# A change to a kernel

A Trainium2 kernel in Tile. Each change is traced through the code before it is run; then its result is given, and at the end why.

## The inputs

From the reference program:

~~~python
kernel_name = 'mk_conv_seq_d2_conv_nhwc256_a2aab9'
def setup_inputs(seed: int = 0):
    np.random.seed(seed)
    _w = jnp.asarray
    def _rec_inputs():
        import jax
        import jax.numpy as jnp
        _gk = jax.random.key(seed)
        x = -0.0002928 + 1 * jax.random.normal(jax.random.fold_in(_gk, 1), (4, 64, 64, 256), jnp.float32)
        return x
    x = _rec_inputs()
    def _L0_conv_setup():
        import jax, jax.numpy as jnp
        import numpy as np
        C = 256
        CQK = C // 8
        key = jax.random.key(seed)
        ks = jax.random.split(key, 8)
        B, H, W = (4, 64, 64)
        inputs = jax.random.normal(ks[0], (B, H, W, C), dtype=jnp.float32)
        s = 1.0 / np.sqrt(C)
        Wq = jax.random.normal(ks[1], (C, CQK), dtype=jnp.float32) * s
        bq = jnp.zeros((CQK,), dtype=jnp.float32)
        Wk = jax.random.normal(ks[2], (C, CQK), dtype=jnp.float32) * s
        bk = jnp.zeros((CQK,), dtype=jnp.float32)
        Wv = jax.random.normal(ks[3], (C, C), dtype=jnp.float32) * s
        bv = jnp.zeros((C,), dtype=jnp.float32)
        gamma = jnp.float32(0.7)
        return {'inputs': inputs, 'Wq': Wq, 'bq': bq, 'Wk': Wk, 'bk': bk, 'Wv': Wv, 'bv': bv, 'gamma': gamma}
    _L0_conv_all = _L0_conv_setup()
    _L0_conv_in = {k: v for k, v in _L0_conv_all.items() if k in ('Wq', 'bq', 'Wk', 'bk', 'Wv', 'bv', 'gamma', )}
    del _L0_conv_all
    def _L1_conv_setup():
        import jax, jax.numpy as jnp
        import numpy as np
        B, H, W, C = (4, 64, 64, 256)
        CQK, CV = (C // 8, C // 2)
        key = jax.random.key(seed)
        ks = jax.random.split(key, 5)
        s = lambda cin: 1.0 / np.sqrt(cin)
        return {'x': jax.random.normal(ks[0], (B, H, W, C), jnp.float32), 'Wf': jax.random.normal(ks[1], (C, CQK), jnp.float32) * s(C), 'bf': jnp.zeros((CQK,), jnp.float32), 'Wg': jax.random.normal(ks[2], (C, CQK), jnp.float32) * s(C), 'bg': jnp.zeros((CQK,), jnp.float32), 'Wh': jax.random.normal(ks[3], (C, CV), jnp.float32) * s(C), 'bh': jnp.zeros((CV,), jnp.float32), 'Wo': jax.random.normal(ks[4], (CV, C), jnp.float32) * s(CV), 'bo': jnp.zeros((C,), jnp.float32)}
    _L1_conv_all = _L1_conv_setup()
    _L1_conv_in = {k: v for k, v in _L1_conv_all.items() if k in ('Wf', 'bf', 'Wg', 'bg', 'Wh', 'bh', 'Wo', 'bo', )}
    del _L1_conv_all
    return {
        "x": x,
        "L0_conv_Wq": _L0_conv_in["Wq"],
        "L0_conv_bq": _L0_conv_in["bq"],
        "L0_conv_Wk": _L0_conv_in["Wk"],
        "L0_conv_bk": _L0_conv_in["bk"],
        "L0_conv_Wv": _L0_conv_in["Wv"],
        "L0_conv_bv": _L0_conv_in["bv"],
        "L0_conv_gamma": _L0_conv_in["gamma"],
        "L1_conv_Wf": _L1_conv_in["Wf"],
        "L1_conv_bf": _L1_conv_in["bf"],
        "L1_conv_Wg": _L1_conv_in["Wg"],
        "L1_conv_bg": _L1_conv_in["bg"],
        "L1_conv_Wh": _L1_conv_in["Wh"],
        "L1_conv_bh": _L1_conv_in["bh"],
        "L1_conv_Wo": _L1_conv_in["Wo"],
        "L1_conv_bo": _L1_conv_in["bo"],
    }
~~~

## The kernel

This version passes the check below. Parts that the changes do not touch are left out, as marked.

~~~python
from contextlib import ExitStack
import concourse.bass as bass
import concourse.tile as tile
from concourse import mybir
from concourse.masks import make_identity
from concourse._compat import with_exitstack
F32 = mybir.dt.float32
F32R = mybir.dt.float32r
I32 = mybir.dt.int32
AF = mybir.ActivationFunctionType
ALU = mybir.AluOpType
AX = mybir.AxisListType
P = 128
QB = 512
QB0 = 256
NT = QB // P
S = 32
DOWN = 2.0**-13
EPS = 2.0**-12
UP = 2.0**12
AHEAD = 3
OUT_AT = "5a 6b 11a 12b 13b 14b"
FIRST_OUT_AT = "2a 3a 5a 5b 5b 6b"
LATE_OUT_AT = "9b 10b 12b"
MOVED_AT = 1
KEEP, AHEAD_OF = 3, 1.0
Q_AHEAD = 6
VALUES_FROM = {7: 7 * 16 + 5, 6: 6 * 16 + 9}
VALUES_AT = [(0, ())] + [(2 * j - 2, (3, 7)) for j in range(1, 6)] + [(10, (1, 5, 9)), (13, (1, 5, 9))]
WIDE = 8
MANUAL_FROM = 8
SEEN_FROM, SEEN_EVERY = 17, 6
SPLIT1 = (0, 2, 4, 6, 8, 10, 12, 14)
MOVED_LAST = (2, 3, 4, 5, 6, 7, 8)
WHOLE_LAST = (12, 14)
MOVED_IMAGE = (2, 3, 5, 6, 8, 9, 11, 12)
MOVED_SUMS = (3, 5, 7, 9, 11, 14)
SUM_MIN, SUM_MAX, VALUE_MAX, GAMMA_MAX = 2.0**-64, 2.0**96, 2.0**16, 2.0**14
def general_path(tc, x, w0, w1, wo, bo, gamma, out):
    nc = tc.nc
    B, N, C = x.shape
    NCC, NB, NI = C // P, N // QB, N // (2 * P)
    D = w0[0].shape[1]
    CV = (w0[4].shape[1], w1[4].shape[1])
    with ExitStack() as ctx:
        const = ctx.enter_context(tc.tile_pool(name="g_const", bufs=1))
        data = ctx.enter_context(tc.tile_pool(name="g_data", bufs=1))
        work = ctx.enter_context(tc.tile_pool(name="g_work", bufs=2))
        ps_st = ctx.enter_context(tc.tile_pool(name="g_ps_st", bufs=2, space=bass.MemoryType.PSUM))
        ps_acc = ctx.enter_context(tc.tile_pool(name="g_ps_acc", bufs=1, space=bass.MemoryType.PSUM))
        ps_side = ctx.enter_context(tc.tile_pool(name="g_ps_side", bufs=2, space=bass.MemoryType.PSUM))
        ident = const.tile([P, P], F32, name="g_ident")
        make_identity(nc, ident)
        ones = const.tile([P, P], F32, name="g_ones")
        nc.vector.memset(ones, 1.0)
        sel = const.tile([P, P], F32, name="g_sel")
        nc.vector.memset(sel, 0.0)
# ... lines 58 to 60 left out
        for l, (q_w, q_b, k_w, k_b, v_w, v_b) in enumerate((w0, w1)):
# ... lines 62 to 64 left out
            ):
                w_sb = const.tile([P, NCC, P], F32, name=f"g_w{what}{l}")
                nc.vector.memset(w_sb, 0.0)
                b_sb = const.tile([P, 1], F32, name=f"g_b{what}{l}")
                nc.vector.memset(b_sb, 0.0)
                for g in (0, 64):
                    nc.vector.memset(b_sb[g + D : g + D + 1, :], extra)
                    nc.sync.dma_start(w_sb[:, :, g : g + D], w_dram.rearrange("(c p) d -> p c d", p=P))
                    nc.sync.dma_start(b_sb[g : g + D, :], b_dram.rearrange("(d o) -> d o", o=1))
                w_list.append(w_sb)
                b_list.append(b_sb)
            v_sb = const.tile([P, NCC, CV[l]], F32, name=f"g_wv{l}")
            nc.sync.dma_start(v_sb, v_w.rearrange("(c p) d -> p c d", p=P))
            wv.append(v_sb)
            vb_sb = const.tile([P, CV[l]], F32, name=f"g_bv{l}")
            nc.sync.dma_start(vb_sb, v_b.partition_broadcast(P))
            bv.append(vb_sb)
        wo_sb = const.tile([P, C], F32, name="g_wo")
        nc.sync.dma_start(wo_sb, wo)
        bo_sb = const.tile([P, C], F32, name="g_bo")
        nc.sync.dma_start(bo_sb, bo.partition_broadcast(P))
        gamma_sb = const.tile([P, 1], F32, name="g_gamma")
        nc.sync.dma_start(gamma_sb, gamma.partition_broadcast(P))
        def side_psum(name):
            return ps_side.tile([P, QB], F32, tag="g_side", name=name)
        with tc.For_i(0, B, 1, name="g_images") as b:
            xT = []
            for j in range(NB):
                x_nat = work.tile([P, NT, C], F32, tag="g_x_nat", name=f"g_x_nat_{j}")
                src = x[bass.ds(b, 1), j * QB : (j + 1) * QB, :].rearrange("b (t p) c -> p (b t) c", p=P)
                nc.sync.dma_start(x_nat, src)
                xT.append(data.tile([P, NCC, QB], F32, tag="g_xT", bufs=NB, name=f"g_xT_{j}"))
                for c in range(NCC):
                    ps = side_psum(f"g_psx_{j}_{c}")
                    for t in range(NT):
                        nc.tensor.transpose(ps[:, t * P : (t + 1) * P], x_nat[:, t, c * P : (c + 1) * P], ident)
                    nc.vector.tensor_copy(xT[j][:, c, :], ps)
            for l in range(2):
                q_t, k_t, v_t = [], [], []
                for j in range(NB):
                    for dst, w_sb, b_sb, what in ((q_t, wq[l], bq[l], "q"), (k_t, wk[l], bk[l], "k")):
                        dst.append(data.tile([P, QB], F32, tag=f"g_{what}", bufs=NB, name=f"g_{what}_{l}_{j}"))
                        ps = side_psum(f"g_ps{what}_{l}_{j}")
                        for c in range(NCC):
                            nc.tensor.matmul(ps, w_sb[:, c, :], xT[j][:, c, :], start=(c == 0), stop=(c == NCC - 1))
                        nc.scalar.activation(dst[j], ps, AF.Identity, bias=b_sb)
                    v_t.append(data.tile([P, NT, CV[l]], F32, tag=f"g_v{l}", bufs=NB, name=f"g_v_{l}_{j}"))
                    for t in range(NT):
                        ps = side_psum(f"g_psv_{l}_{j}_{t}")[:, : CV[l]]
                        for c in range(NCC):
                            tok = slice(t * P, (t + 1) * P)
                            nc.tensor.matmul(
                                ps, xT[j][:, c, tok], wv[l][:, c, :], start=(c == 0), stop=(c == NCC - 1)
                            )
                        nc.vector.tensor_add(v_t[j][:, t, :], ps, bv[l])
                for j in range(NB):
                    m8 = work.tile([P, NT, NB], F32, tag="g_m8", name=f"g_m8_{l}_{j}")
                    diag = work.tile([P, NT, P], F32, tag="g_diag", name=f"g_diag_{l}_{j}")
                    for t in range(NT):
# ... lines 124 to 130 left out
                        m = work.tile([P, 1], F32, tag="g_m", name=f"g_m_{l}_{j}_{t}")
# ... lines 132 to 136 left out
                    acc = ps_acc.tile([P, NCC, QB], F32, tag="g_acc", name=f"g_acc_{l}_{j}")
                    p_sum = work.tile([P, 2, QB], F32, tag="g_p_sum", name=f"g_p_sum_{l}_{j}")
                    for i in range(NI):
                        st = ps_st.tile([P, 2, QB], F32, tag="g_st", name=f"g_st_{l}_{j}_{i}")
# ... lines 141 to 147 left out
                        p = work.tile([P, 2, QB], F32, tag="g_p", name=f"g_p_{l}_{j}_{i}")
# ... lines 149 to 166 left out
                    r = work.tile([P, QB], F32, tag="g_r", name=f"g_r_{l}_{j}")
                    nc.vector.reciprocal(r, ps)
                    o_sb = work.tile([P, NCC, QB], F32, tag="g_o", name=f"g_o_{l}_{j}")
# ... lines 170 to 175 left out
                    y = work.tile([P, NT, C], F32, tag="g_y", name=f"g_y_{j}")
# ... lines 177 to 188 left out
def fast_path(ctx: ExitStack, tc: tile.TileContext, x, w0, w1, wo, bo, gamma, out, off):
    nc = tc.nc
    B, N, C = x.shape
    NCC = C // P
    NB = N // QB
    D = w0[0].shape[1]
    CV = (w0[4].shape[1], w1[4].shape[1])
    W = C + 2
    ROW = C + 4
    assert C == 2 * P and CV == (C, P) and D == 32 and N % QB == 0
    G = (4, 2)
    NQ = (N // QB0, N // QB)
    NI = (N // (G[0] * P), N // (G[1] * P))
    NS = QB0 // P
    NH = N // QB0
    split = [[l == 0 or i in SPLIT1 for i in range(NI[l])] for l in range(2)]
    V1 = NI[1] - sum(split[1])
    PER_LAYER = NQ[0] * NI[0]
    PER_IMAGE = 2 * PER_LAYER
    assert NQ[1] * NI[1] == PER_LAYER
    const = ctx.enter_context(tc.tile_pool(name="const", bufs=1))
    data = ctx.enter_context(tc.tile_pool(name="data", bufs=1))
    work = ctx.enter_context(tc.tile_pool(name="work", bufs=2))
    dram = ctx.enter_context(tc.tile_pool(name="dram", bufs=1, space=bass.MemoryType.DRAM))
    ps_main = ctx.enter_context(tc.tile_pool(name="ps_main", bufs=1, space=bass.MemoryType.PSUM))
    ps_side = ctx.enter_context(tc.tile_pool(name="ps_side", bufs=2, space=bass.MemoryType.PSUM))
    turned = {}
    def load_squares(key, tokens):
        t = work.tile([P, NCC, QB0], F32, tag="squares", bufs=2, name="squares_" + "_".join(map(str, key)))
        for c in range(NCC):
            for a in range(P // S):
                ch = c * P + a * S
                nc.sync.dma_start(
                    t[a * S : (a + 1) * S, c, :].rearrange("j (b i) -> j b i", i=S),
                    tokens[:, ch : ch + S].rearrange("(b j) i -> j b i", j=S),
                )
        turned[key] = t
    def load_half(b, h):
        if b < B and h < NH:
            load_squares((b, 0, h), x[b, h * QB0 : (h + 1) * QB0, :])
    rows = {}
    LEAD_BUFS = sum(split[1])
    LEAD = V1 // NS
    def load_first(h):
        if h < NH:
            tiles = []
            for n in range(h * NS, (h + 1) * NS):
                tiles.append(data.tile([P, C], F32, tag="v1", bufs=V1, name=f"x_nat_{n}"))
                nc.sync.dma_start(tiles[-1], x[0, n * P : (n + 1) * P, :])
            rows[0, 0, h] = (tiles, ident)
    ident = work.tile([P, NT, QB0], F32, tag="moved", bufs=1, name="ident")[:, 0, :P]
# ... lines 240 to 242 left out
    ident_dram = dram.tile([P, P], F32, name="ident_dram")
    nc.sync.dma_start(ident_dram, ident)
    ones = const.tile([P, 1], F32, name="ones")
    nc.vector.memset(ones, 1.0)
    quarters = const.tile([P, NT], F32, name="quarters")
# ... lines 248 to 250 left out
    inverse = const.tile([P, 2, N // P], F32, name="inverse")
    seen_v = const.tile([P, 2, NH], F32, name="seen_v")
    down = const.tile([P, 1], F32, name="down")
# ... lines 254 to 256 left out
    bv1 = const.tile([P, 1], F32, name="bv1")
    gamma_sb = const.tile([P, 1], F32, name="gamma")
    wo_sb = const.tile([P, C], F32, name="wo")
    for l, (q_w, q_b, k_w, k_b, v_w, v_b) in enumerate((w0, w1)):
        queue = (nc.scalar, nc.gpsimd)[l]
        w_sb = work.tile([P, NCC, 2 * D], F32, tag="small", bufs=4, name=f"wqk_whole{l}")
        b_sb = const.tile([P, 1], F32, name=f"bqk{l}")
# ... lines 264 to 266 left out
        w_parts = const.tile([P, NCC, 4 * D], F32R, name=f"wqk{l}")
# ... lines 268 to 272 left out
        v_sb = const.tile([P, NCC, CV[l]], F32, name=f"wv{l}")
# ... lines 274 to 278 left out
    def side_psum(name):
        return ps_side.tile([P, QB], F32, tag="side", name=name)
    v0 = []
    for j in range(NB):
        forms = {}
        for what, col in (("h", 1.0), ("l", 0.0), ("d", -EPS)):
            t = const.tile([P, NT, ROW], F32R, tag=f"v0{what}_{j}", name=f"v0{what}_{j}")
# ... lines 286 to 289 left out
    bias = dram.tile([2, C], F32, name="bias")
    def bias_unit():
        rows = work.tile([P, C], F32, tag="small", bufs=4, name="bias_v")
# ... lines 293 to 295 left out
        wide_bias = work.tile([P, P], F32, tag="small", bufs=4, name="wide_bias")
        nc.vector.memset(wide_bias, 1.0)
        nc.vector.tensor_scalar(wide_bias, wide_bias, bv1, None, ALU.mult)
        ps = side_psum("ps_bias")[:, :C]
        nc.tensor.matmul(ps, wide_bias, wo_sb, start=True, stop=True)
        rows = work.tile([P, C], F32, tag="small", bufs=4, name="bias_o")
# ... lines 302 to 306 left out
    q_t, moved_sums, first_p, later_sums, v_whole = {}, {}, [], [], {}
    todo = {}
    now = [-1]
    def put(n, slot, *stages):
        todo.setdefault((n, slot), []).extend(stages)
    def lead_psum(key, name, tag):
        if key < (0, 0, 2 * AHEAD):
            return ps_main.tile([P, QB], F32, tag=tag, name=name)
        return side_psum(name)
    def transpose_stages(b, l, h):
        key = (b, l, h)
        lead = b == l == 0 and h % 2 == 1
        def turn():
            tag = "v1_parts" if lead else "xT"
            xT[key] = data.tile([P, NCC, QB0], F32, tag=tag, bufs=LEAD_BUFS if lead else 1, name=f"xT_{b}_{l}_{h}")
# ... lines 322 to 332 left out
        def cut():
            x_parts[key] = [
                (data if lead else work).tile(
                    [P, NCC, QB0],
                    F32R,
                    tag="v1_parts" if lead else "squares",
                    bufs=LEAD_BUFS if lead else 2,
                    name=f"x{what}_{b}_{l}_{h}",
                )
                for what in "hl"
            ]
            nc.scalar.copy(x_parts[key][0], xT[key])
        def rest():
            nc.vector.tensor_sub(x_parts[key][1], xT[key], x_parts[key][0].bitcast(F32))
            if b == l == 0:
                load_first(h + LEAD)
        return turn, cut, rest
    def qk_stages(b, l, h):
        key = (b, l, h)
# ... lines 352 to 356 left out
        def multiply():
            t["ps"] = side_psum(f"psqk_{b}_{l}_{h}")[:, :QB0]
            for c in range(NCC):
                for n in range(2):
                    nc.tensor.matmul(
                        t["ps"],
                        wqk[l][:, c, :],
                        x_parts[key][n][:, c, :],
                        start=(c == n == 0),
                        stop=(c == NCC - 1 and n == 1),
                    )
        def take():
            t["parts"] = data.tile(
                [P, QB0],
                F32R,
                tag="v1_parts" if lead else "qk_parts",
                bufs=LEAD_BUFS if lead else 1,
                name=f"qk_parts_{b}_{l}_{h}",
            )
            nc.scalar.copy(t["parts"][bottom, :].bitcast(F32), t["ps"][top, :])
        def add():
            whole = t["parts"][bottom, :].bitcast(F32)
            nc.vector.scalar_tensor_tensor(whole, t["ps"][bottom, :], bqk[l][bottom, :], whole, ALU.add, ALU.add)
        def cut():
            nc.scalar.copy(t["parts"][top, :], t["parts"][bottom, :].bitcast(F32))
        def rest():
            parts = t["parts"]
            nc.vector.tensor_sub(parts[bottom, :], parts[bottom, :].bitcast(F32), parts[top, :].bitcast(F32))
            if part == 0:
                qk_dram[b, l, j] = dram.tile([2, 2, D, QB], F32, name=f"qk_dram_{b}_{l}_{j}")
# ... lines 387 to 389 left out
            if b == l == 0:
                near = parts.rearrange("(h w d) n -> h w d n", h=2, w=2)
                load_k(b, l, j, cols, near)
                if h == 0:
                    load_q(b, l, j, cols, near)
        return multiply, take, add, cut, rest
    def v_stages(b, l, h):
        key = (b, l, h)
# ... lines 398 to 400 left out
        def multiply():
            t["ps"] = ps = lead_psum(key, f"psv_{b}_{l}_{h}", "pair")[:, : NS * CV[l]].rearrange("p (t c) -> p t c", c=CV[l])
            for n in range(NS):
                for c in range(NCC):
                    nc.tensor.matmul(
                        ps[:, n, :],
                        xT[key][:, c, n * P : (n + 1) * P],
                        wv[l][:, c, :],
                        start=(c == 0),
                        stop=(c == NCC - 1),
                    )
        def look(high, seen):
            ps = side_psum(f"look_{b}_{h}").rearrange("p (t c) -> p t c", c=C)
            nc.scalar.activation(ps, high.bitcast(F32), AF.Abs, accum_out=seen)
        def take():
            ps = t["ps"]
            seen = seen_v[:, l, h : h + 1]
            if cut_v:
                if l == 0:
                    tiles = slice(part * NS, (part + 1) * NS)
                    t["forms"] = [v0[j][what][:, tiles, :C] for what in ("h", "l", "d")]
                else:
                    v = data.tile([P, 3 * NS, P], F32R, tag="v1_parts", bufs=sum(split[1]), name=f"v_{b}_{h}")
                    t["forms"] = [v[:, n * NS : (n + 1) * NS, :] for n in range(3)]
                    v_t[b, h] = dict(zip("hld", t["forms"]))
                if b == B - 1 and h in WHOLE_LAST and l == 1:
                    v_whole[h] = (
                        const.tile([P, G[1], P], F32, tag=kept_whole, name=f"v_whole_{h}")
                        if h == NH - 2
                        else work.tile([P, G[1], P], F32, tag="moved", bufs=1, name=f"v_whole_{h}")
                    )
                    nc.scalar.copy(v_whole[h], ps)
                nc.scalar.activation(t["forms"][0], ps, AF.Copy, scale=1.0 - DOWN)
                if b == l == 0:
                    put(SEEN_FROM + SEEN_EVERY * h, "b", lambda: look(t["forms"][0], seen))
                else:
                    nc.scalar.activation(t["forms"][1], ps, AF.Abs, accum_out=seen)
            else:
                v_t[b, h] = data.tile([P, G[1], P], F32, tag="v1", bufs=V1, name=f"v_{b}_{h}")
                nc.scalar.copy(v_t[b, h], ps)
                nc.scalar.activation(ps, ps, AF.Abs, accum_out=seen)
        def rest():
            if cut_v:
                high, low, d = t["forms"]
                nc.vector.scalar_tensor_tensor(d, high.bitcast(F32), -1.0 - EPS, t["ps"], ALU.mult, ALU.add)
                nc.vector.scalar_tensor_tensor(low, d.bitcast(F32), UP, high.bitcast(F32), ALU.mult, ALU.add)
        return multiply, take, rest
    def project_stages(b, l, h):
        return transpose_stages(b, l, h), qk_stages(b, l, h), v_stages(b, l, h)
    def load_rows(dst, parts, which, order):
        for n, h in enumerate(order):
            nc.gpsimd.dma_start(dst[n * D : (n + 1) * D, :], parts[h, which])
    def load_q(b, l, j, cols=slice(0, QB), parts=None):
        if (b, l, j) not in q_t:
            q_t[b, l, j] = data.tile([P, QB], F32R, tag="q", bufs=2, name=f"q_{b}_{l}_{j}")
        parts = qk_dram[b, l, j].bitcast(F32R) if parts is None else parts
        load_rows(q_t[b, l, j][:, cols], parts, 0, (0, 0, 1, 1))
    def load_k(b, l, j, cols=slice(0, QB), parts=None):
        if (b, l, j) not in k_t:
            k_t[b, l, j] = data.tile([P, QB], F32R, tag="k", bufs=NB, name=f"k_{b}_{l}_{j}")
        parts = qk_dram[b, l, j].bitcast(F32R) if parts is None else parts
        load_rows(k_t[b, l, j][:, cols], parts, 1, (0, 1, 0, 1))
    def nothing():
        pass
    moved_until, in_slot = [0.0, 0.0], {}
    last_block = B * PER_IMAGE - NI[1]
    free_at = {n: -1.0 for n in range(WIDE)}
    free_at.update({(j, what): -1.0 for j in (NB - 2, NB - 1) for what in "hld"})
# ... lines 469 to 471 left out
    def wide(name, until, dtype=F32):
        step = now[0] % PER_IMAGE - PER_LAYER
        until_step = until - (now[0] - now[0] % PER_IMAGE) - PER_LAYER
        def may_have(k):
            if isinstance(k, int):
                return True
            if isinstance(k, str):
                return step >= 0 and now[0] // PER_IMAGE == B - 1
            if dtype != F32R or step < 0:
                return False
            return now[0] // PER_IMAGE == B - 1 or until_step < VALUES_FROM[k[0]]
        which = min((k for k in free_at if may_have(k)), key=free_at.get)
        free_at[which] = until
        while any(held is not None and held == in_slot.get(which) for _, _, _, held in later_sums):
            later_sums.pop(0)[2]()
        in_slot[which] = name
        if isinstance(which, str):
            return const.tile([P, NT, QB0], dtype, tag=which, name=name)
        if not isinstance(which, int):
            return v0[which[0]][which[1]][:, :, :C]
        return work.tile([P, NT, QB0], dtype, tag=f"wide{which}", bufs=1, name=name)
    def small(name):
        return work.tile([P, C], F32, tag="small", bufs=4, name=name)
    class Step:
        def __init__(self, b, l, j, i):
            self.n = b * PER_IMAGE + l * PER_LAYER + j * NI[l] + i
            self.b, self.l, self.j, self.i = b, l, j, i
            self.first, self.last = i == 0, i == NI[l] - 1
            self.split = split[l][i]
            self.of_last = self.n >= last_block
            if self.of_last and i in WHOLE_LAST:
                self.split = False
            self.late = b == B - 1 and l == 1
            self.moved = MOVED_LAST if self.of_last else MOVED_IMAGE if self.late else MOVED_SUMS
            self.key = f"{b}_{l}_{j}_{i}"
        def scores(self):
            b, l, j, i = self.b, self.l, self.j, self.i
            n = 2 * QB // G[l]
            q0 = j * n % QB
            index = j * NI[1] + i
            in_pair = index > 0 and index % 2 == 0 if l == 1 else b > 0 and j == i == 0
            tag = "pair" if in_pair else "st"
            st = ps_main.tile([P, G[l], n], F32, tag=tag, name=f"st_{self.key}")
            for g in range(G[l]):
                kt = G[l] * i + g
                nc.tensor.matmul(
                    st[:, g, :],
                    k_t[b, l, kt // NT][:, kt % NT * P : (kt % NT + 1) * P],
                    q_t[b, l, j * n // QB][:, q0 : q0 + n],
                    start=True,
                    stop=True,
                )
            s_flat = st.rearrange("p g n -> p (g n)").rearrange("p (a n) -> p a n", n=QB0)
            if self.split:
                self.high = wide(f"high_{self.key}", self.n + 0.6, F32R)
                nc.scalar.activation(self.high, s_flat, AF.Exp, bias=down)
            kept = self.n - 0.3 if l == 0 else self.n + 1.8
            if l == 1 and i in self.moved:
                a = self.moved.index(i) % 2 if self.late else 0
                moved_until[a] = max(moved_until[a], self.n - 0.4) + 2.3
                kept = max(kept, moved_until[a])
            self.p = wide(f"p_{self.key}", kept)
            nc.scalar.activation(self.p, s_flat, AF.Exp)
        def move_sum(self):
            b, j, i = self.b, self.j, self.i
            if self.l == 1 and i in self.moved:
                order, both = self.moved.index(i), 1 + self.late
                if order < both:
                    tag = accumulators[2 * (j % 2) + order] if self.late else "moved"
                    pool = const if self.late else work
                    moved_sums[b, j, order] = pool.tile(
                        [P, NT, QB0], F32, tag=tag, bufs=1, name=f"p_sum_moved_{b}_{j}_{order}"
                    )
                    nc.gpsimd.dma_start(moved_sums[b, j, order], self.p)
                else:
                    nc.gpsimd.dma_start(moved_sums[b, j, order % both], self.p, accum_op=ALU.add)
                if both == 2 and i == self.moved[-1]:
                    nc.gpsimd.dma_start(moved_sums[b, j, 0], moved_sums[b, j, 1], accum_op=ALU.add)
        def cut_low(self):
            if self.split:
                self.low = wide(f"low_{self.key}", self.n + 0.7, F32R)
                nc.vector.tensor_sub(self.low, self.p, self.high.bitcast(F32))
        def cut_both(self):
            if self.split:
                self.d = wide(f"d_{self.key}", self.n + (1.0 if self.l == 0 else 1.9), F32R)
                nc.vector.scalar_tensor_tensor(
                    self.d, self.low.bitcast(F32), -UP, self.high.bitcast(F32), ALU.mult, ALU.add
                )
        def add_up(self, p_sum):
            if self.l == 0 or self.i in self.moved:
                return
            kept = [i for i in range(NI[1]) if i not in self.moved]
            if self.i == kept[0]:
                first_p.append(self.p)
                return
            def issue():
                other = first_p.pop(0) if self.i == kept[1] else p_sum
                nc.vector.tensor_add(p_sum, other, self.p)
            later_sums.append((1.15, self.n + (KEEP if self.n < last_block else 0), issue, f"p_{self.key}"))
        def products_first(self, acc, s, what):
            p, v, which = {
# ... lines 573 to 575 left out
            for g in range(G[0]):
                nc.tensor.matmul(
                    acc[2 * s + which][:, :width],
                    p[:, g, s * P : (s + 1) * P],
# ... lines 580 to 582 left out
                )
        def products_second(self, acc, parts, halves=(slice(0, QB // QB0),), between=None):
            v = v_t[self.b, self.i]
            if self.of_last and self.i in v_whole:
                v = v_whole[self.i]
            last_split = max(i for i in SPLIT1 if not (self.of_last and i in WHOLE_LAST))
            for part in parts:
                p, v_part, which, first, last = {
                    "h": lambda: (self.high, v["h"], 0, self.i == SPLIT1[0], False),
                    "l": lambda: (self.low, v["l"], 0, False, self.i == last_split),
                    "d": lambda: (self.d, v["d"], 1, False, False),
                    "whole": lambda: (self.p, v, 1, self.i == 1, self.last),
                }[part]()
                for cols in halves:
                    if between and cols is not halves[0]:
                        between()
                    for g in range(G[1]):
                        nc.tensor.matmul(
                            acc[which].rearrange("p (a n) -> p a n", n=QB0)[:, cols, :],
                            v_part[:, g, :],
# ... lines 603 to 606 left out
    def out_rows(b, j, s):
        row = j * QB0 + s * P
        return out[b, row : row + P, :]
    def take_first(b, j, acc, o, s):
        o.append(work.tile([P, W], F32, tag="o", name=f"o_{b}_{j}_{s}"))
        nc.scalar.activation(o[s], acc[2 * s][:, :W], AF.Copy, scale=1.0 + EPS)
    def end_first(b, j, acc, o, n_next):
# ... lines 614 to 616 left out
        jj, part = divmod(j, QB // QB0)
        x_old = x_res.pop((b, j))
        def residual(s):
            def issue():
                n = j * NS + s
                g = work.tile([P, 1], F32, tag="g", name=f"g_{key}_{s}")
                nc.vector.reciprocal(inverse[:, 0, n : n + 1], o[s][:, C : C + 1])
                nc.vector.tensor_mul(g, inverse[:, 0, n : n + 1], gamma_sb)
                x_new = small(f"x1_{key}_{s}")
                if j == NQ[0] - 1:
                    if s == 0:
                        rows[b, 1, NH - 1] = ([], idents.pop(b))
                    rows[b, 1, NH - 1][0].append(x_new)
                nc.vector.scalar_tensor_tensor(x_new, o[s][:, :C], g, x_old[s], ALU.mult, ALU.add)
                if part == 0 and s == 0:
                    x1_dram[b, jj] = dram.tile([QB, C], F32, name=f"x1_dram_{b}_{jj}")
                row = part * QB0 + s * P
                if j < NQ[0] - 1:
                    nc.sync.dma_start(x1_dram[b, jj][row : row + P, :], x_new)
                nc.gpsimd.dma_start(out_rows(b, j, s), x_new, accum_op=ALU.add)
            return issue
        if j < NQ[0] - 1:
            put(n_next + 1, "b", residual(0))
            put(n_next + 2, "b", residual(1))
        else:
            put(n_next, "a", residual(0))
            put(n_next, "b", residual(1))
    def take_first_two(b, j, acc):
        o = []
        for h in range(QB // QB0):
            o.append(work.tile([P, W], F32, tag="o", name=f"o_{b}_{j}_{h}"))
            nc.scalar.activation(o[h][:, :QB0], acc[0][:, h * QB0 : (h + 1) * QB0], AF.Copy, scale=1.0 + EPS)
        return o
    def end_second(b, j, acc, p_sum, o, n_next):
        key = f"{b}_{j}"
        sums = [None]
        def add_moved():
            nc.vector.tensor_add(p_sum, p_sum, moved_sums[b, j, 0])
        def fold():
            sums[0] = data.tile([P, QB], F32, tag="xT", bufs=1, name=f"sums_{key}")
            nc.vector.tensor_add(sums[0].rearrange("p (a n) -> p a n", n=QB0), p_sum[:, :NS, :], p_sum[:, NS:, :])
        wait = j < NQ[1] - 1
        if not wait:
            while later_sums:
                later_sums.pop(0)[2]()
        for h in range(QB // QB0):
            nc.vector.tensor_add(o[h][:, :QB0], o[h][:, :QB0], acc[1][:, h * QB0 : (h + 1) * QB0])
        held = {}
        def store():
            held["dram"] = dram.tile([P, QB], F32, name=f"sums_dram_{key}")
            nc.sync.dma_start(held["dram"], sums[0])
        def gather():
            held["rows"] = data.tile([P, NT, P], F32, tag="xT", bufs=1, name=f"rows_{key}")
            for t in range(NT):
                part = held["dram"][:, t * P : (t + 1) * P].rearrange("(g r) q -> r g q", r=S)
                nc.sync.dma_start(held["rows"][t * S : (t + 1) * S, :, :], part)
        def add_rows():
            rows = held["rows"]
            nc.vector.tensor_add(rows[:, : NT // 2, :], rows[:, : NT // 2, :], rows[:, NT // 2 :, :])
            nc.vector.tensor_add(rows[:, 0, :], rows[:, 0, :], rows[:, 1, :])
        n = j * NT
        def count():
            held["ps"] = ps = side_psum(f"ps_sums_{key}")
            if "rows" in held:
                nc.tensor.matmul(ps[:, :NT], held["rows"][:, 0, :], quarters, start=True, stop=True)
                return
            for t in range(NT):
                nc.tensor.matmul(
                    ps[:, t : t + 1], sums[0][:, t * P : (t + 1) * P], ones[:, :1], start=True, stop=True
                )
        def divide():
            nc.vector.reciprocal(inverse[:, 1, n : n + NT], held["ps"][:, :NT])
        def output(h):
            def multiply():
                held[h] = ps = side_psum(f"pso_{key}_{h}").rearrange("p (s c) -> p s c", c=C)
                for s in range(NS):
                    nc.tensor.matmul(ps[:, s, :], o[h][:, s * P : (s + 1) * P], wo_sb, start=True, stop=True)
            def give():
                for s in range(NS):
                    t = h * NS + s
                    y = small(f"y_{key}_{t}")
                    nc.scalar.activation(y, held[h][:, s, :], AF.Copy, scale=inverse[:, 1, n + t : n + t + 1])
                    row = j * QB + t * P
                    nc.gpsimd.dma_start(out[b, row : row + P, :], y, accum_op=ALU.add)
            return multiply, give
        out_at = OUT_AT if wait and b < B - 1 else LATE_OUT_AT if wait else FIRST_OUT_AT
        if wait:
            put(n_next + MOVED_AT, "b", lambda: later_sums.append((1.15, n_next + 3, add_moved, None)))
            put(n_next + MOVED_AT, "b", lambda: later_sums.append((0.6, n_next + 4, fold, f"p_sum_{b}_{j}")))
        else:
            put(n_next, "b", add_moved)
            put(n_next + 1, "b", fold)
        out_at = out_at.split()
        put_all(n_next, " ".join(out_at[:-3]), (store, gather, add_rows))
        count_at, *outputs_at = [int(at[:-1]) for at in out_at[-3:]]
        put(n_next + count_at, "b", count)
        put(n_next + count_at + 1, "a", divide)
        for h, at in enumerate(outputs_at):
            multiply, give = output(h)
            put(n_next + at, "b", multiply)
            put(n_next + at + 1, "b", give)
    ending = {}
    def load_last_rows():
        ending["x"] = []
        for h in range(QB // QB0):
            t = work.tile([P, NS, C], F32, tag="squares", bufs=2, name=f"x_last_{h}")
            row = N - QB + h * QB0
            nc.sync.dma_start(t, out[B - 1, row : row + QB0, :].rearrange("(s p) c -> p s c", p=P))
            ending["x"] += [t[:, n, :] for n in range(NS)]
    def last_sums(p_sum):
        for p in (steps[-2].p, moved_sums[B - 1, NQ[1] - 1, 0], steps[-1].p):
            nc.vector.tensor_add(p_sum, p_sum, p)
        ending["sums"] = sums = data.tile([P, QB], F32, tag="xT", bufs=1, name="sums_last")
        nc.vector.tensor_add(sums.rearrange("p (a n) -> p a n", n=QB0), p_sum[:, :NS, :], p_sum[:, NS:, :])
    def last_denominators():
        ps = side_psum("ps_last")
        for t in range(NT):
            nc.tensor.matmul(
                ps[:, t : t + 1], ending["sums"][:, t * P : (t + 1) * P], ones[:, :1], start=True, stop=True
            )
        nc.vector.reciprocal(inverse[:, 1, -NT:], ps[:, :NT])
        in_range(inverse[:, 1, -NT:])
        nc.vector.tensor_scalar(low, size, 1.0, None, ALU.is_lt)
    def count_off():
        count = side_psum("count")[:1, :1]
        nc.tensor.matmul(count, ones, low, start=True, stop=True)
        nc.scalar.copy(off, count)
    def last_outputs(acc, o):
        halves = range(QB // QB0)
        ps = [ps_main.tile([P, 2, QB], F32, tag=("st", "pair")[h], name=f"pso_last_{h}") for h in halves]
        count_off()
        for h in halves:
            nc.vector.tensor_add(o[h][:, :QB0], o[h][:, :QB0], acc[1][:, h * QB0 : (h + 1) * QB0])
            for s in range(NS):
                nc.tensor.matmul(ps[h][:, s, :C], o[h][:, s * P : (s + 1) * P], wo_sb, start=True, stop=True)
        for t in range(NT):
            n = N // P - NT + t
            h, s = divmod(t, NS)
            y = ending["x"][t]
            nc.vector.scalar_tensor_tensor(y, ps[h][:, s, :C], inverse[:, 1, n : n + 1], y, ALU.mult, ALU.add)
            row = N - QB + t * P
            (nc.sync, nc.scalar)[h].dma_start(out[B - 1, row : row + P, :], y)
    def run(stages):
        for u in stages:
            u()
# ... lines 762 to 768 left out
    where = {(s.b, s.l, s.j, s.i): n for n, s in enumerate(steps)}
    def put_all(n, at, stages):
        for where, stage in zip(at.split(), stages):
            put(n + int(where[:-1]), where[-1], stage)
    def put_half(n, b, h, at):
        (turn, cut, rest), qk, v = project_stages(b, 1, h)
        load = nothing if h == NH - 1 else lambda: load_squares((b, 1, h), x1_rows(b, h))
        put_all(n, at, (load, turn, cut, rest, qk[0], qk[1], qk[2], qk[3], qk[4], v[0], v[1], v[2]))
    def put_next(n, b, h, at):
        (turn, cut, rest), qk, v = project_stages(b, 0, h)
        def keep():
            turn()
            xT_dram[b, h] = dram.tile([P, NCC, QB0], F32, name=f"xT_dram_{b}_{h}")
            nc.sync.dma_start(xT_dram[b, h], xT[b, 0, h])
        load = lambda: load_half(b, h)
        put_all(n, at, (load, keep, cut, rest, qk[0], qk[1], qk[2], qk[3], qk[4]))
    def put_values(m, b, h):
        v = v_stages(b, 0, h)
        def fetch():
            xT[b, 0, h] = work.tile([P, NCC, QB0], F32, tag="squares", bufs=2, name=f"xT_again_{b}_{h}")
            nc.sync.dma_start(xT[b, 0, h], xT_dram[b, h])
        put(m - 3, "a", fetch)
        put(m, "b", v[0])
        put(m + 1, "a", v[1])
        put(m + 1, "b", v[2])
    idents = {}
    def load_ident(b):
        idents[b] = work.tile([P, P], F32, tag="ident", bufs=1, name=f"ident_{b}")
        nc.sync.dma_start(idents[b], ident_dram)
    def plan(n, b, l, j):
        if l == 0 and j == NQ[0] // 2:
            put(n, "b", lambda: load_ident(b))
        if l == 0 and j >= 1:
            put_half(n, b, j - 1, "3b 5b 5b 6b 7b 8a 8b 8b 9b 8b 9a 11b")
# ... lines 803 to 814 left out
    def x1_rows(b, h):
        jj, part = divmod(h, QB // QB0)
        return x1_dram[b, jj][part * QB0 : (part + 1) * QB0, :]
    steps[0].scores()
    steps[1].scores()
# ... lines 820 to 822 left out
    keys = [(b, l, j) for b in range(B) for l in range(2) for j in range(NB)][NB:]
    acc, p_sum, o = None, None, []
    tensor_clock, vector_clock = 0.0, 0.0
    put(1, "b", bias_unit)
    size = const.tile([P, 1], F32, name="size")
    low = const.tile([P, 1], F32, name="low")
    def in_range(sums_inverse):
        n = sums_inverse.shape[-1]
        good = small("good")[:, :n]
        nc.vector.tensor_scalar(good, sums_inverse, 1.0 / SUM_MAX, None, ALU.is_ge)
        nc.vector.scalar_tensor_tensor(good, sums_inverse, 1.0 / SUM_MIN, good, ALU.is_le, ALU.mult)
        nc.vector.tensor_reduce(low, good, AX.X, ALU.min)
        nc.vector.tensor_mul(size, size, low)
    def sizes():
        nc.vector.tensor_mul(size, gamma_sb, gamma_sb)
        nc.vector.tensor_scalar(size, size, GAMMA_MAX**2, None, ALU.is_le)
    def seen_values(l):
        good = small("good")[:, :NH]
        nc.vector.tensor_scalar(good, seen_v[:, l, :], VALUE_MAX, None, ALU.is_le)
        nc.vector.tensor_reduce(low, good, AX.X, ALU.min)
        nc.vector.tensor_mul(size, size, low)
    put(PER_LAYER - 14, "b", sizes)
    for b in range(B):
        put(b * PER_IMAGE + PER_LAYER - 12, "b", lambda: seen_values(0))
        put(b * PER_IMAGE + PER_LAYER + 5, "b", lambda: in_range(inverse[:, 0, :]))
        put(b * PER_IMAGE + PER_LAYER + NI[1] + 6, "b", lambda: seen_values(1))
        if b < B - 1:
            put((b + 1) * PER_IMAGE + NI[0] + 2, "b", lambda: in_range(inverse[:, 1, :]))
    put(last_block + 12, "b", lambda: in_range(inverse[:, 1, :-NT]))
    put(last_block + 10, "b", load_last_rows)
    for n, s in enumerate(steps):
        if s.first:
            plan(n, s.b, s.l, s.j)
    ordered = ExitStack()
    for n, s in enumerate(steps):
        now[0] = n
        b, l, j = s.b, s.l, s.j
        if n == last_block:
            tc.mark_branch_hint_location("in_range", "LikelyTaken", mybir.ALL_ENGINES)
        if n == MANUAL_FROM:
            ordered.enter_context(tc.manual_schedule())
        if s.first:
            o = []
            acc = [ps_main.tile([P, QB], F32, tag=f"acc{a}", name=f"acc{a}_{b}_{l}_{j}") for a in range(2)]
            if l == 0:
                pair = ps_main.tile([P, 2, QB], F32, tag="pair", name=f"acc_pair_{b}_{j}")
                acc += [pair[:, a, :] for a in range(2)]
            if l == 1:
                p_sum = wide(f"p_sum_{b}_{j}", n + NI[1] + MOVED_AT + 2.5)
        if l == 0 and s.i == NI[0] - 3:
            x_res[b, j] = []
            for t in range(NS):
                x_res[b, j].append(small(f"x_res_{b}_{j}_{t}"))
                row = (j * NS + t) * P
                nc.sync.dma_start(x_res[b, j][t], x[b, row : row + P, :])
                nc.sync.dma_start(out_rows(b, j, t), bias[1, :].partition_broadcast(P))
        if l == 0 and s.i == NI[0] - 2:
            for t in range(NS):
                nc.gpsimd.dma_start(x_res[b, j][t], bias[0, :].partition_broadcast(P), accum_op=ALU.add)
        ahead = steps[n + Q_AHEAD] if n + Q_AHEAD < len(steps) else None
        if ahead is not None and ahead.first:
            k = (ahead.b, ahead.l, ahead.j * (QB0, QB)[ahead.l] // QB)
            if k not in q_t:
# ... lines 886 to 888 left out
        after, later = (steps[n + k] if n + k < len(steps) else beyond for k in (1, 2))
        early = []
        if b == l == j == 0 and s.i + AHEAD < NB:
            early = [project_stages(0, 0, 2 * (s.i + AHEAD) + k) for k in range(2)]
            run([u for x in early for u in x[0]])
        run(todo.pop((n, "a"), []))
        s.move_sum()
        if l == 0:
            s.cut_both()
            after.cut_low()
        else:
# ... lines 900 to 905 left out
            if n < len(steps) - 2:
                s.add_up(p_sum)
        if l == 1:
            if n == len(steps) - 2:
                while later_sums:
                    later_sums.pop(0)[2]()
                last_sums(p_sum)
            if s.last:
                o = take_first_two(b, j, acc)
            if s.first and j == 0:
                s.products_second(acc, ("h", "l"))
            later.scores()
            run(todo.pop((n, "b"), []))
            while later_sums and (later_sums[0][1] <= n or vector_clock + later_sums[0][0] <= tensor_clock + AHEAD_OF):
                took, _, issue, _ = later_sums.pop(0)
                issue()
                vector_clock += took
            behind = steps[n - 1] if not s.first and steps[n - 1].split else None
            if s.last and behind:
                behind.products_second(acc, ("d",))
            if n == len(steps) - 1:
                halves = [slice(k, k + 1) for k in range(QB // QB0)]
                s.products_second(acc, ("whole",), halves, last_denominators)
            elif not (s.first and j == 0):
                s.products_second(acc, ("h", "l") if s.split else ("whole",))
            if not s.last and behind:
                behind.products_second(acc, ("d",))
            if n == len(steps) - 1:
                last_outputs(acc, o)
            elif s.last:
                vector_clock += 0.8
                end_second(b, j, acc, p_sum, o, n + 1)
        else:
            for half, what in ((0, "h"), (0, "l"), (1, "h"), (1, "l")) if s.first or s.last else ((0, "h"), (1, "h"), (0, "l"), (1, "l")):
# ... lines 940 to 956 left out
def tile_two_attention_layers(tc: tile.TileContext, *args):
    nc = tc.nc
    with tc.tile_pool(name="flag", bufs=1) as pool:
        off = pool.tile([1, 1], I32, name="off")
        fast_path(tc, *args, off)
        flag = nc.values_load(off[0:1, 0:1], min_val=0, max_val=4 * P, skip_runtime_bounds_check_because="a count")
        with tc.If(flag < 1, preferred_fallthrough_block=False, label="in_range") as usual:
            pass
        with usual.Else():
            general_path(tc, *args)
_INS = [
# ... lines 968 to 971 left out
def kernel(**inputs):
# ... lines 973 to 977 left out
    for name in _INS:
# ... lines 979 to 982 left out
        a[name] = nc.dram_tensor(f"in_{name}", v.shape, mybir.dt.from_np(v.dtype), kind="ExternalInput").ap()
    shape = inputs["x"].shape
    out = nc.dram_tensor("out", shape, F32, kind="ExternalOutput").ap()
# ... lines 986 to 1001 left out
~~~

## The check

Each version is built for the chip and then run in the instruction-level simulator with its race detector on. The run must end, and the outputs must be finite and agree with the reference within bounds. A version can fail by a data race, a semaphore race, a deadlock, NaN or inf, wrong values, a read of memory that it has not written, or a refusal by the build. The simulator fills memory that was never written with NaN and refuses most reads of bytes that still belong to an earlier tile. Tile gives a tile its slot at its first write; tiles of one tag take their slots in the order in which the code first writes them, while other ready work may be reordered; a deadlock over slots is found when the kernel is built. The race detector takes semaphore waits and drains, with what follows from them, as order. Queue order serves between TensorE's matmuls and transposes, except in the row-tile case below; on another engine it does not order a compute instruction's write after an earlier compute instruction's read, whatever the distance. It also counts as data races, when nothing orders them, two engines on one PSUM bank and 32-partition quadrant, reads included; two matmuls from different row tiles of one tiling mode into one bank and quadrant; and two Pool instructions in which different Q7 cores both read or both write the same 16 partitions, the cores being counted from each operand's start partition. A wait on an engine's compute instruction covers its earlier compute instructions. Most reads of SBUF or PSUM bytes last written under another tensor's name are refused, padding included.

## Change 1, to the kernel above

~~~diff
--- before.py
+++ after.py
@@ -30,7 +30,7 @@
 WIDE = 8
 MANUAL_FROM = 8
 SEEN_FROM, SEEN_EVERY = 17, 6
-SPLIT1 = (0, 2, 4, 6, 8, 10, 12, 14)
+SPLIT1 = (0, 2, 4, 6, 8, 10, 12, 13, 14)
 MOVED_LAST = (2, 3, 4, 5, 6, 7, 8)
 WHOLE_LAST = (12, 14)
 MOVED_IMAGE = (2, 3, 5, 6, 8, 9, 11, 12)
@@ -652,6 +652,10 @@
         sums = [None]
         def add_moved():
             nc.vector.tensor_add(p_sum, p_sum, moved_sums[b, j, 0])
+        def join_moved():
+            while any(held == f"p_sum_{b}_{j}" for _, _, _, held in later_sums):
+                later_sums.pop(0)[2]()
+            nc.gpsimd.dma_start(p_sum, moved_sums[b, j, 0], accum_op=ALU.add)
         def fold():
             sums[0] = data.tile([P, QB], F32, tag="xT", bufs=1, name=f"sums_{key}")
             nc.vector.tensor_add(sums[0].rearrange("p (a n) -> p a n", n=QB0), p_sum[:, :NS, :], p_sum[:, NS:, :])
@@ -701,7 +705,10 @@
             return multiply, give
         out_at = OUT_AT if wait and b < B - 1 else LATE_OUT_AT if wait else FIRST_OUT_AT
         if wait:
-            put(n_next + MOVED_AT, "b", lambda: later_sums.append((1.15, n_next + 3, add_moved, None)))
+            if b == B - 1:
+                put(n_next + MOVED_AT, "b", lambda: later_sums.append((1.15, n_next + 3, add_moved, None)))
+            else:
+                put(n_next + 2, "a", join_moved)
             put(n_next + MOVED_AT, "b", lambda: later_sums.append((0.6, n_next + 4, fold, f"p_sum_{b}_{j}")))
         else:
             put(n_next, "b", add_moved)
~~~

### Trace

1. The hunks.
   - `SPLIT1` gains 13. This touches `split[1]`, `V1`, `LEAD_BUFS`, `LEAD`, the tags `v1` and `v1_parts`, the products' start/stop flags, and the `wide` slots.
   - `join_moved` is new: a GpSimd accumulating DMA from `moved_sums[b, j, 0]` into `p_sum`, preceded by a flush of `later_sums`.
   - `put` of `add_moved` stays only for `b == B - 1`. Otherwise `join_moved` goes at `n_next + 2`, "a".

2. Counts. `NI[1]` = 16 and `sum(split[1])` = 9, so `V1` = 7 and `LEAD` = 7 // 2 = 3. `v1_parts` grows by 3072 B and `v1` shrinks by 1024 B, so 2048 B more per partition; the whole total cannot be formed. Three lead halves take 6 `x_nat` tiles in 7 slots, and `load_first(h + LEAD)` continues in order. `v_stages` is partly left out, so how `cut_v` is set is not visible.

3. Do the accumulation flags still close? In an ordinary block `last_split` = 14; in the last block 12 and 14 are whole and it is 13. Step 14 issues "h", "l" of 14, then `behind` "d" of 13. Step 15 issues "d" of 14 before "whole", which stops. `acc[1]` starts at i = 1 with "whole", before "d" of 0. These close.

4. Is `join_moved` legal? It is F32 to F32 in SBUF, and accumulation issued from GpSimd is the path the Trainium skill's DMA page requires. `moved_sums` is next rewritten at i = 3 of the next block, after step `n_next + 2`. The operand is legal.

5. Does `fold` see the moved sum? `fold` is appended at `n_next + 1`, "b", with held name `f"p_sum_{b}_{j}"`. `join_moved` runs at `n_next + 2`, "a", and its loop pops while any entry has `held == f"p_sum_{b}_{j}"`. That entry is `fold` itself. If `fold` was not issued at `n_next + 1`, the loop issues it now, and the DMA follows. So `sums[0]` lacks steps 3, 5, 7, 9, 11, 14 of the block for b < 3, j < 7. `divide` then inverts a denominator that is too small: finite, wrong outputs.

6. Do the `wide` slots hold two neighbouring split steps? Take b < 3, layer 1, j = 7, where image steps are 112 to 127. For a `v0` slot `may_have` needs `until_step < VALUES_FROM` (105 or 117), which is false at i = 11 and later. String slots need the last image. Only the 8 integer slots remain, and `min(..., key=free_at.get)` takes one without testing that it is free.

7. Times relative to the block. Moved p tiles end at: 3 → 4.9, 5 → 7.2, 7 → 9.5, 9 → 11.8, 11 → 14.1, 14 → 16.4. After step 11's `scores` for 13, the 8 slots hold: p_sum 19.5, p13 14.8, p11 14.1, p12 13.8, high13 13.6, low12 12.7, high12 12.6, d10 11.9. The layer 1 cut lines (900 to 905) are left out, so both orders of `cut_both` and `after.cut_low` are tried, as layer 0 places them before `later.scores()`.

8. Order d, then low. At step 12, d12 (13.9) replaces d10 and low13 (13.7) replaces high12; this wait is met by d12 and by product "h" of 12 on TensorE. high14 (14.6) replaces low12. p14 (16.4) replaces high13. At step 13 the smallest end is low13's 13.7, so d13 gets the slot of low13. But `cut_both` reads `self.low` while writing `self.d`: d13 waits for the release of low13, which waits for d13. That is a cycle.

9. Order low, then d. At step 12 low13 takes d10's slot, and d12 takes high12's at 12.6. d12 reads high12 as its other input, so the same cycle appears one step earlier.

10. Does the earlier `SPLIT1` meet this? There high13 and low13 do not exist. After step 11 one slot ending at 11.8 remains; d12 takes it, high14 takes d10's, p14 takes high12's, low14 takes low12's and p15 takes p12's. No instruction writes over its own input. The cycle thus comes from the added 13.

11. Earlier blocks have `v0` slots for F32R tiles, and the last image has more slots, so block j = 7 of images 0 to 2 is the tight one. Flushing `later_sums` in `wide` releases only pending p reads and does not free low13 or high12.

12. Weighing. The missing moved sum of step 5 would give wrong values on every run that ends. The slot cycle of steps 8 and 9 is met sooner, because slot deadlocks are found during the build. It depends on the placement of the hidden cut calls, but both plausible orders lead to it. The forecast is a deadlock over `wide` slots, with wrong values behind it.

Verdict before the run: it deadlocks (chance of passing: 2 in 100).

### Result

The version deadlocked.

~~~text
DeadlockException: Deadlock detected!
Tile p_0_1_7_14_9323 (needed by I-9324, InstActivation from kernel.py::534) is waiting for a slot of tag 'wide0' of pool 'work' (bufs=1); all of that tag's slots are held by high_0_1_7_13_9301.
Tile d_0_1_7_13_9332 (needed by I-9333, InstTensorScalarPtr from kernel.py::557) is waiting for a slot of tag 'wide3' of pool 'work' (bufs=1); all of that tag's slots are held by low_0_1_7_13_9316.
Tile st_1_0_0_0_9359 (needed by I-9360, InstMatmult from kernel.py::517) is waiting for a slot of tag 'pair' of pool 'ps_main' (bufs=1); all of that tag's slots are held by st_0_1_7_14_9318.
If the tiles on a line above must be live at the same time, raise bufs= for their tag or give some of them another tag.
  line 995, in kernel: with tile.TileContext(nc) as tc:
~~~

## Trying a fix

Steps 8 and 5 of the trace found both faults. Step 8 gives the cycle on `wide3`: `d_0_1_7_13` needs the slot of `low_0_1_7_13`, its input. The `wide0` line has `p_0_1_7_14` behind `high_0_1_7_13`, and `st_1_0_0_0` follows. Step 5 gives `join_moved` popping `fold` first.

~~~diff
--- before.py
+++ after.py
@@ -470,5 +470,5 @@
     kept_whole, accumulators = late_slots[0], late_slots[1:5]
     free_at.update({tag: -1.0 for tag in late_slots[5:]})
-    def wide(name, until, dtype=F32):
+    def wide(name, until, dtype=F32, apart=()):
         step = now[0] % PER_IMAGE - PER_LAYER
         until_step = until - (now[0] - now[0] % PER_IMAGE) - PER_LAYER
@@ -481,5 +481,5 @@
                 return False
             return now[0] // PER_IMAGE == B - 1 or until_step < VALUES_FROM[k[0]]
-        which = min((k for k in free_at if may_have(k)), key=free_at.get)
+        which = min((k for k in free_at if may_have(k) and in_slot.get(k) not in apart), key=free_at.get)
         free_at[which] = until
         while any(held is not None and held == in_slot.get(which) for _, _, _, held in later_sums):
@@ -505,4 +505,6 @@
             self.moved = MOVED_LAST if self.of_last else MOVED_IMAGE if self.late else MOVED_SUMS
             self.key = f"{b}_{l}_{j}_{i}"
+            crowded = l == 1 and split[1][i] and split[1][i - 1]
+            self.busy = [f"{what}_{b}_{l}_{j}_{i - 1}" for what in ("high", "low", "d")] if crowded else []
         def scores(self):
             b, l, j, i = self.b, self.l, self.j, self.i
@@ -524,5 +526,5 @@
             s_flat = st.rearrange("p g n -> p (g n)").rearrange("p (a n) -> p a n", n=QB0)
             if self.split:
-                self.high = wide(f"high_{self.key}", self.n + 0.6, F32R)
+                self.high = wide(f"high_{self.key}", self.n + 0.6, F32R, self.busy)
                 nc.scalar.activation(self.high, s_flat, AF.Exp, bias=down)
             kept = self.n - 0.3 if l == 0 else self.n + 1.8
@@ -531,5 +533,5 @@
                 moved_until[a] = max(moved_until[a], self.n - 0.4) + 2.3
                 kept = max(kept, moved_until[a])
-            self.p = wide(f"p_{self.key}", kept)
+            self.p = wide(f"p_{self.key}", kept, apart=self.busy)
             nc.scalar.activation(self.p, s_flat, AF.Exp)
         def move_sum(self):
@@ -554,5 +556,6 @@
         def cut_both(self):
             if self.split:
-                self.d = wide(f"d_{self.key}", self.n + (1.0 if self.l == 0 else 1.9), F32R)
+                inputs = [f"high_{self.key}", f"low_{self.key}"]
+                self.d = wide(f"d_{self.key}", self.n + (1.0 if self.l == 0 else 1.9), F32R, self.busy + inputs)
                 nc.vector.scalar_tensor_tensor(
                     self.d, self.low.bitcast(F32), -UP, self.high.bitcast(F32), ALU.mult, ALU.add
@@ -654,7 +657,6 @@
             nc.vector.tensor_add(p_sum, p_sum, moved_sums[b, j, 0])
         def join_moved():
-            while any(held == f"p_sum_{b}_{j}" for _, _, _, held in later_sums):
-                later_sums.pop(0)[2]()
             nc.gpsimd.dma_start(p_sum, moved_sums[b, j, 0], accum_op=ALU.add)
+            later_sums.append((0.6, n_next + 4, fold, f"p_sum_{b}_{j}"))
         def fold():
             sums[0] = data.tile([P, QB], F32, tag="xT", bufs=1, name=f"sums_{key}")
@@ -708,7 +710,7 @@
             if b == B - 1:
                 put(n_next + MOVED_AT, "b", lambda: later_sums.append((1.15, n_next + 3, add_moved, None)))
+                put(n_next + MOVED_AT, "b", lambda: later_sums.append((0.6, n_next + 4, fold, f"p_sum_{b}_{j}")))
             else:
                 put(n_next + 2, "a", join_moved)
-            put(n_next + MOVED_AT, "b", lambda: later_sums.append((0.6, n_next + 4, fold, f"p_sum_{b}_{j}")))
         else:
             put(n_next, "b", add_moved)
~~~

By the trace's end times, `p` of step 14 now takes the slot of `p` 12, whose add the flush issues, and `d` of 13 takes that of `p` 11, read only by a DMA already issued. `fold` is queued after the join and still before the store. The risks are `low` of 14 waiting for a product of step 13, later images, and the 2048 B more per partition. All 13 splits stay, and no slot is added. Chance of passing: 57 in 100.

The patched version passed the check.

The run confirms the patched version as a whole; it was not run on a chip, and no hunk was tested alone. It cures the slot cycle: `apart` bars the holders of inputs. Queuing `fold` after the join gives up its place at `n_next + MOVED_AT`. The forecast's "read only by a DMA" is false: step 11's "whole" product reads `self.p` too, issued earlier. "All 13 splits" can only mean index 13; `SPLIT1` has nine entries.

## Why change 1 failed

A one-buffer tag needs its holder released before the next first write, so an instruction must not be given the slot of a tile that it reads. `min(..., key=free_at.get)` never tested this. Before the change no two neighbouring steps of layer 1 were split, which left `d` an earlier end than its inputs'. The sum has its own rule: `fold` reads `p_sum`, so `join_moved` has to come before it in the code.

On a chip. The build stops while the instructions are being ordered, so no program exists and nothing reaches a chip.

The trace in hindsight. The forecast was right, and step 8 decided it. Slips that do not touch it: step 1 says that `add_moved` stays only for `b == B - 1`, but the `else` branch still puts it for the last block of the earlier images; step 6's 112 to 127 count from the start of layer 1, not of the image. Steps 8 and 9 rested on left-out cut lines. The message fits d before low, so step 9's alternative did not occur. Step 5's missing moved sum follows from the printed loop, but no run showed it: the build stopped first, and the patched version mends it in the same patch.

To carry over. When a change adds live tiles to a hand-made slot chooser that ranks by estimated end times, replay the choices in the tightest block and check that no instruction's output is given the slot of one of its own inputs, or of a tile whose remaining reads wait for that output.
